# A change to a kernel

A Trainium2 kernel in raw Bass. Each change is traced through the code before it is run; then its result is given, and at the end why.

## The inputs

From the reference program:

~~~python
kernel_name = 'mk_perceiver_d2_seqx_r8_900b1e'
~~~

The reference program's inputs, by name, type and shape:

~~~text
x: float32 [16, 32, 256]
ctx_2048: float32 [16, 512, 256]
mask_BxS2_ik0: int32 [16, 512]
L0_xattn_wq: float32 [256, 256]
L0_xattn_bq: float32 [256]
L0_xattn_wkv: float32 [512, 256]
L0_xattn_bkv: float32 [512]
L0_xattn_wp: float32 [256, 256]
L0_xattn_bp: float32 [256]
L0_attn_Wq: float32 [256, 2048]
L0_attn_Wk: float32 [256, 2048]
L0_attn_Wv: float32 [256, 2048]
L0_attn_Wo: float32 [2048, 256]
L0_attn_lambda_q1: float32 [64]
L0_attn_lambda_k1: float32 [64]
L0_attn_lambda_q2: float32 [64]
L0_attn_lambda_k2: float32 [64]
L0_attn_gn_weight: float32 [2048]
L0_attn_gn_bias: float32 [2048]
L0_ffn_w_gating: float32 [2, 256, 1024]
L0_ffn_w_linear: float32 [1024, 256]
L1_xattn_Wq: float32 [256, 256]
L1_xattn_bq: float32 [256]
L1_xattn_Wk: float32 [256, 256]
L1_xattn_bk: float32 [256]
L1_xattn_Wv: float32 [256, 256]
L1_xattn_bv: float32 [256]
L1_xattn_Wo: float32 [256, 256]
L1_xattn_bo: float32 [256]
L1_xattn_ln_gamma: float32 [256]
L1_xattn_ln_beta: float32 [256]
L1_xattn_residual_scale: float32 []
L1_attn_wq_down: float32 [256, 192]
L1_attn_q_norm_w: float32 [192]
L1_attn_wq_up: float32 [192, 2048]
L1_attn_wq_rope: float32 [192, 1024]
L1_attn_wkv_down: float32 [256, 64]
L1_attn_kv_norm_w: float32 [64]
L1_attn_wkv_up: float32 [64, 4096]
L1_attn_wk_rope: float32 [256, 64]
L1_attn_wo: float32 [2048, 256]
L1_ffn_w_fc: float32 [1024, 256]
L1_ffn_w_proj: float32 [256, 1024]
~~~

## The kernel

This version passes the check below. Parts that the changes do not touch are left out, as marked.

~~~python
import concourse.bass as bass
from concourse import mybir
from contextlib import ExitStack
F32 = mybir.dt.float32
BF16 = mybir.dt.bfloat16
FP8 = mybir.dt.float8e4
I32 = mybir.dt.int32
U32 = mybir.dt.uint32
U16 = mybir.dt.uint16
ALU = mybir.AluOpType
ACT = mybir.ActivationFunctionType
AX = mybir.AxisListType
P = 128
NB = 16
SQ = 32
D = 256
NC = D // P
ROWS = NB * SQ
NT = ROWS // P
BPT = P // SQ
KEYS = 512
KT = KEYS // P
H = 16
DH = D // H
HG = 4
G = H // HG
HP = 2
NP = H // HP
GW = HP * DH
VW = GW + 1
# ... lines 31 to 36 left out
def wait(eng, sem, value):
    if isinstance(value, int) and value <= 0:
        return
    eng.wait_ge(sem, value)
class Chain:
    def __init__(self, eng, sem):
        self.eng, self.sem, self.n = eng, sem, 0
    def link(self, ins):
        self.n += 1
        ins.then_inc(self.sem, 1)
        self.eng.wait_ge(self.sem, self.n)
    def mark(self, ins):
        self.n += 1
        ins.then_inc(self.sem, 1)
# ... lines 51 to 57 left out
    def take(self, shape, dt=F32):
        shape = shape[1:]
        size = {F32: 4, BF16: 2, FP8: 1, I32: 4}[dt]
        n = 1
        for length in shape:
            n *= length
        words = -(-n * size // 4)
        assert self.at + words <= self.words, (self.at, words, self.words)
        v = self.tensor[:, self.at:self.at + words]
        self.at += words
        if dt != F32:
            v = v.bitcast(dt)
        names = "abcd"[:len(shape)]
        if len(shape) == 1:
            return v
        sizes = {names[i]: shape[i] for i in range(1, len(shape))}
        return v.rearrange(f"p ({' '.join(names)}) -> p {' '.join(names)}", **sizes)
PHASE_NAMES = ("x0", "a0", "f0", "x1", "m1", "f1")
SHARED = {
    "stats": (2 * NT,) * 6, "norm": (NT, 0, 0, 0, 0, 0), "var": (1, 1, 1, 2, 1, 1), "rstd": (1, 1, 1, 2, 1, 1),
    "y": (2 * NT, NT, NT, 2 * NT, NT, NT), "yT": (2, 1, 1, 2, 1, 1), "yT_act": (2, 1, 1, 2, 1, 1),
    "yT_dve": (2, 1, 1, 2, 1, 1), "out": (NC,) * 6, "out_act": (1,) * 6, "out_dve": (1,) * 6, "back": (2,) * 6,
}
def front_sems(sem, e, name):
    i = PHASE_NAMES.index(name)
    at = Named(**{k: sum(v[:i]) for k, v in SHARED.items()})
    return Named(at=at, w=sem(f"{name}_weights"), **e.shared)
def front_dve(nc, v, e, s, to_pe=True):
    for t in range(NT):
        nc.vector.bn_stats(e.stats[:, t, :], e.X[:, t, :]).then_inc(s.stats, 1)
    v.wait_ge(s.stats, s.at.stats + NT)
    for t in range(NT):
        nc.vector.bn_aggr(e.mv[:, t, :], e.stats[:, t, :]).then_inc(s.stats, 1)
    v.wait_ge(s.stats, s.at.stats + 2 * NT)
    nc.vector.tensor_scalar(e.ve, e.mv[:, :, 1], EPS, None, ALU.add).then_inc(s.var, 1)
    v.wait_ge(s.rstd, s.at.rstd + 1)
    for t in range(NT):
        nc.vector.tensor_scalar(e.Y[:, t, :], e.X[:, t, :], e.mv[:, t, 0:1], e.rstd[:, t:t + 1],
                                ALU.subtract, ALU.mult).then_inc(s.y if to_pe else s.norm, 1)
def front_pool(nc, g, e, s, n):
    g.wait_ge(s.var, s.at.var + n)
    nc.gpsimd.tensor_tensor(e.rstd, e.ve, e.neghalf, ALU.pow).then_inc(s.rstd, 1)
def qdq_rows(nc, ch, rows, n, q):
    ch.link(nc.vector.tensor_reduce(q.m[:, 0:n], rows, AX.X, ALU.max, apply_absolute_value=True))
    ch.link(nc.vector.tensor_scalar(q.s[:, 0:n], q.m[:, 0:n], 1.0 / 127.0, 1e-8, ALU.mult, ALU.max))
    ch.link(nc.vector.reciprocal(q.r[:, 0:n], q.s[:, 0:n]))
    for i in range(n):
        ch.mark(nc.vector.tensor_scalar(rows[:, i, :], rows[:, i, :], q.r[:, i:i + 1], ROUND, ALU.mult, ALU.add))
    ch.join()
    ch.link(nc.vector.tensor_scalar(rows, rows, ROUND, 127.0, ALU.subtract, ALU.min))
    for i in range(n):
        ch.mark(nc.vector.tensor_scalar(rows[:, i, :], rows[:, i, :], -127.0, q.s[:, i:i + 1], ALU.max, ALU.mult))
    ch.join()
def out_project_pe(nc, pe, e, s, products):
    for f in range(NC):
        for i, (lhsT, rhs) in enumerate(products):
            last = nc.tensor.matmul(e.B[f], lhsT(f), rhs, start=(i == 0), stop=(i == len(products) - 1))
        last.then_inc(s.out, 1)
    pe.wait_ge(s.out_act, s.at.out_act + 1)
    pe.wait_ge(s.out_dve, s.at.out_dve + 1)
    for t in range(NT):
        for f in range(NC):
            last = nc.tensor.transpose(e.B[2 + t // 2][:, (t % 2) * D + f * P:(t % 2) * D + (f + 1) * P],
                                       e.outT[:, f, t * P:(t + 1) * P], e.ident)
        if t % 2:
            last.then_inc(s.back, 1)
def out_act(nc, act, e, s, bias=None, scale=1.0, out=None):
    act.wait_ge(s.out, s.at.out + 1)
    nc.scalar.activation((out or e.outT)[:, 0, :], e.B[0], ACT.Identity,
                         bias=0.0 if bias is None else bias[:, 0:1], scale=scale).then_inc(s.out_act, 1)
def out_dve(nc, v, e, s, bias=None, scale=1.0):
    v.wait_ge(s.out, s.at.out + 2)
    nc.vector.tensor_scalar(e.outT[:, 1, :], e.B[1], scale, 0.0 if bias is None else bias[:, 1:2],
                            ALU.mult, ALU.add).then_inc(s.out_dve, 1)
def residual_dve(nc, v, e, s, ch):
    for t in range(NT):
        if t % 2 == 0:
            v.wait_ge(s.back, s.at.back + t // 2 + 1)
        ch.mark(nc.vector.tensor_tensor(e.X[:, t, :], e.B[2 + t // 2][:, (t % 2) * D:(t % 2 + 1) * D], e.X[:, t, :],
                                        ALU.add))
    ch.join()
def rows_T_pe(nc, pe, e, s, rows, n, banks=(0, 1)):
    for t in range(NT):
        pe.wait_ge(s.y, s.at.y + NT * n + t + 1)
        for c in range(NC):
            last = nc.tensor.transpose(e.B[banks[c]][:, t * P:(t + 1) * P], rows[:, t, c * P:(c + 1) * P], e.ident)
    last.then_inc(s.yT, 1)
    pe.wait_ge(s.yT_act, s.at.yT_act + n + 1)
    pe.wait_ge(s.yT_dve, s.at.yT_dve + n + 1)
class Batch:
    def __init__(self, t, u, width=BPT):
        self.t, self.u, self.width, self.slot = t, u, width, u % 2
    def count(self, k, c):
        return self.t * (self.width * k) + (self.u * k + c)
    def next(self):
        return Batch(self.t, self.u + 1, self.width)
    def prev(self):
        return Batch(self.t, self.u - 1, self.width)
def xattn(nc, e, take, sem, L0, d):
# ... lines 157 to 163 stand in the diff
    s_pv, s_o, s_rc = sem(f"{nm}_pv"), sem(f"{nm}_o"), sem(f"{nm}_rc")
    s_qT, s_qT_act, s_qT_dve = sem(f"{nm}_qT"), sem(f"{nm}_qT_act"), sem(f"{nm}_qT_dve")
    s_wq, s_wT, s_wT_dve = sem(f"{nm}_wqdq"), sem(f"{nm}_wT"), sem(f"{nm}_wT_dve")
    s_kv_in = sem(f"{nm}_wkv_in")
    s_small, s_ones, s_chain = sem(f"{nm}_small"), sem(f"{nm}_ones"), sem(f"{nm}_chain")
    wq, wp = take([P, NC, D]), take([P, NC, D])
    wqT, wpT = (take([P, NC, D]), take([P, NC, D])) if L0 else (wq, wp)
    wkv = take([P, NC, 2 * D])
# ... lines 172 to 179 stand in the diff
    rc = take([P, 4, G])
    if L0:
        q = Named(m=take([P, NT]), s=take([P, NT]), r=take([P, NT]))
        nmx = take([P, HG])
        pr = [take([P, KEYS]) for _ in range(2)]
        pT = [take([P, KT, P]) for _ in range(2)]
    else:
        clip = [take([P, 2, H * SQ]) for _ in range(2)]
        pTk = [[take([P, H * SQ]) for _ in range(KT)] for _ in range(2)]
        maski = take([P, NB, KT], I32)
        m01, mb = take([P, NB, KT]), take([P, NB, KT])
        gam, bet, rs = take([P, D]), take([P, D]), take([P, 1])
        delta = take([P, NT, D])
    B = e.B
    U, S, T, O = (B[0], B[1]), (B[2], B[3], B[4], B[5]), (B[4], B[5]), (B[6], B[7])
    n_weights = 6 if L0 else 10
    def load_ctx(sp, b):
        sp.dma_start(ctxT[b % CB], d.ctxT[b].rearrange("(c p) n -> p c n", p=P)).then_inc(ctx_in[b % CB], 16)
    def sync(sp):
        cols = lambda a: a.rearrange("(c p) n -> p c n", p=P)
        for dst, src in ((wkv[:, :, 0:D], cols(d.wkT)), (wkv[:, :, D:2 * D], cols(d.wvT))):
            sp.dma_start(dst, src).then_inc(s_kv_in, 16)
        load_ctx(sp, 0)
        loads = [(wq, cols(d.wq)), (wp, cols(d.wp)), (bv, d.bv.partition_broadcast(P))]
        loads += [(dst, src.rearrange("(c p) -> p c", p=P)) for dst, src in ((bq, d.bq), (bk, d.bk), (bo, d.bo))]
        if not L0:
            loads += [(maski, d.mask), (gam, d.gamma.partition_broadcast(P)),
                      (bet, d.beta.partition_broadcast(P)), (rs, d.rs.partition_broadcast(P))]
        assert len(loads) == n_weights
        for dst, src in loads:
            sp.dma_start(dst, src, allow_slow_non_contiguous=True).then_inc(s.w, 16)
        for b in range(1, NB):
            if b >= CB:
# ... lines 213 to 219 stand in the diff
        g.wait_ge(s_qT_dve, 1)
        for b in range(NB):
            wait(g, s_scores, 4 * (b - 1))
            for h in range(NC):
                cols = qT[:, h, b * SQ:(b + 1) * SQ]
                nc.gpsimd.tensor_tensor(qbd[b % 2][:, h, :, :], cols.unsqueeze(1).to_broadcast([P, HG, SQ]),
                                        e.headmask.unsqueeze(2).to_broadcast([P, HG, SQ]), ALU.mult).then_inc(s_qbd, 1)
        if not L0:
            front_pool(nc, g, e, s, 2)
# ... lines 229 to 236 stand in the diff
        if i < 2:
            for c in range(NC):
                last = nc.tensor.matmul(bank, wkv[:, c, i * P:(i + 1) * P], x[:, c, :],
                                        start=(c == 0), stop=(c == NC - 1))
        else:
            for kk in range(2):
                k = 2 * (i - 2) + kk
                for c in range(NC):
                    last = nc.tensor.matmul(bank[:, kk * D:(kk + 1) * D], x[:, c, k * P:(k + 1) * P],
                                            wkv[:, c, D:2 * D], start=(c == 0), stop=(c == NC - 1))
        last.then_inc(s_unit, 1)
# ... lines 248 to 273 stand in the diff
    def turn(pe, b, g):
        pe.wait_ge(s_exp, 4 * b + g + 1)
        wait(pe, (s_pT_act, s_pT_dve)[g % 2], 2 * b + g // 2)
        for k in range(KT):
            last = nc.tensor.transpose(T[g % 2][:, k * P:(k + 1) * P], pr[g % 2][:, k * P:(k + 1) * P], e.ident)
        last.then_inc(s_pT, 1)
    def values(pe, b, g):
# ... lines 281 to 341 stand in the diff
            if L0:
                batch_rows_pe(pe, b)
            else:
                batch_cols_pe(pe, b)
        if L0:
            for g in (2, 3):
                turn(pe, NB - 1, g)
            for g in (2, 3):
                values(pe, NB - 1, g)
        rows_T_pe(nc, pe, e, s, orow, 1)
        if L0:
            pe.wait_ge(s_wT_dve, 2)
        out_project_pe(nc, pe, e, s, [(lambda f, c=c: wpT[:, c, f * P:(f + 1) * P], e.yT[:, c, :]) for c in range(NC)])
    def unit_act(act, b, i):
# ... lines 356 to 375 stand in the diff
        nc.scalar.activation(pr[g % 2], S[g % 2], ACT.Exp, bias=nmx[:, g:g + 1]).then_inc(s_exp, 1)
    def exp_cols(act, b, k):
        act.wait_ge(s_mx, 4 * b + k // 2 * 2 + 2)
        if k == 0:
            wait(act, s_pv, 4 * (b - 1))
        nc.scalar.activation(pTk[b % 2][k], clip[k // 2][:, k % 2, :], ACT.Exp, bias=mb[:, b, k:k + 1],
                             scale=m01[:, b, k:k + 1]).then_inc(s_exp, 1)
    def copy_pT_act(act, b, g):
        act.wait_ge(s_pT, 4 * b + g + 1)
        wait(act, s_pv, 4 * b + g - 1)
        nc.scalar.activation(pT[g % 2].rearrange("p k q -> p (k q)"), T[g % 2], ACT.Copy).then_inc(s_pT_act, 1)
    def batch_rows_act(act, b):
# ... lines 388 to 411 stand in the diff
            else:
                batch_cols_act(act, b)
        if L0:
            copy_pT_act(act, NB - 1, 2)
        act.wait_ge(s.yT, s.at.yT + 2)
        nc.scalar.activation(e.yT[:, 0, :], B[0], ACT.Copy).then_inc(s.yT_act, 1)
        if L0:
            out_act(nc, act, e, s, bias=bo)
        else:
            act.wait_ge(s_small, 2)
            out_act(nc, act, e, s, bias=bs, scale=rs[:, 0:1])
    def maximum(v, b, g):
        v.wait_ge(s_scores, 4 * b + g + 1)
        nc.vector.tensor_reduce(nmx[:, g:g + 1], S[g % 2], AX.X, ALU.max, negate=True).then_inc(s_mx, 1)
    def copy_pT_dve(v, b, g):
        v.wait_ge(s_pT, 4 * b + g + 1)
        wait(v, s_pv, 4 * b + g - 1)
        nc.vector.tensor_copy(pT[g % 2].rearrange("p k q -> p (k q)"), T[g % 2]).then_inc(s_pT_dve, 1)
    def clip_cols(v, b, i):
        kp, r = i // 2, i % 2
        v.wait_ge(s_scores, 4 * b + i + 1)
        wait(v, s_exp, 4 * b + 2 * kp - 2)
        dst = clip[kp].rearrange("p k (h r n) -> p (k h) r n", h=NC, r=2)[:, :, r, :]
        nc.vector.tensor_scalar(dst, S[i].rearrange("p (a n) -> p a n", n=P), 50.0, -50.0, ALU.min, ALU.max)\
          .then_inc(s_mx, 1)
    def take_out(v, b):
        v.wait_ge(s_pv, 4 * b + 4)
        o = O[b % 2][:, 0:G * VW].rearrange("p (g w) -> p g w", g=G)
        if L0:
            nc.vector.reciprocal(rc[:, 0, :], o[:, :, GW]).then_inc(s_rc, 1)
            v.wait_ge(s_rc, b + 1)
        else:
            nc.vector.reciprocal(rc[:, 1, :], o[:, :, GW]).then_inc(s_rc, 1)
            v.wait_ge(s_rc, 4 * b + 1)
            nc.vector.tensor_tensor(rc[:, 2, :], o[:, :, GW], rc[:, 1, :], ALU.mult).then_inc(s_rc, 1)
            v.wait_ge(s_rc, 4 * b + 2)
            nc.vector.scalar_tensor_tensor(out=rc[:, 3, :], in0=rc[:, 2, :], scalar=1e-8, in1=o[:, :, GW],
                                           op0=ALU.add, op1=ALU.mult).then_inc(s_rc, 1)
            v.wait_ge(s_rc, 4 * b + 3)
            nc.vector.reciprocal(rc[:, 0, :], rc[:, 3, :]).then_inc(s_rc, 1)
            v.wait_ge(s_rc, 4 * b + 4)
        u, t = b % BPT, b // BPT
        for j in range(HG):
            a, f = 32 * j, slice(j * DH, (j + 1) * DH)
            dst = orow[32 * u:32 * u + 32, t, :].rearrange("p (g f) -> p g f", g=G)
            nc.vector.tensor_tensor(dst[:, :, f], o[a:a + 32, :, (j % HP) * DH:(j % HP + 1) * DH],
                                    rc[a:a + 32, 0, :].unsqueeze(2).to_broadcast([32, G, DH]), ALU.mult)\
              .then_inc(s_o, 1)
    def batch_rows_dve(v, b):
        maximum(v, b, 0)
# ... lines 462 to 479 stand in the diff
        if not L0:
# ... lines 481 to 491 stand in the diff
            ch.link(nc.vector.tensor_scalar(rs, rs, 0.0, 0.3, ALU.max, ALU.min))
        nc.vector.tensor_scalar(bs, bq, DH ** -0.5, None, ALU.mult).then_inc(s_small, 1)
        front_dve(nc, v, e, s, not L0)
        if L0:
# ... lines 496 to 508 stand in the diff
            else:
                batch_cols_dve(v, b)
        if L0:
            copy_pT_dve(v, NB - 1, 3)
            take_out(v, NB - 1)
        v.wait_ge(s_o, 4 * NB)
        if L0:
            for t in range(NT):
                ch.mark(nc.vector.tensor_tensor(orow[:, t, :], orow[:, t, :], bv, ALU.add))
            ch.join()
            qdq_rows(nc, ch, orow, NT, q)
            v.sem_inc(s.y, NT)
        else:
            v.wait_ge(s_qT_act, 1)
            ch.link(nc.vector.tensor_scalar(bs, bo, rs[:, 0:1], None, ALU.mult))
            v.sem_inc(s_small, 1)
            for t in range(NT):
                nc.vector.tensor_tensor(orow[:, t, :], orow[:, t, :], bv, ALU.add).then_inc(s.y, 1)
        v.wait_ge(s.yT, s.at.yT + 2)
        nc.vector.tensor_copy(e.yT[:, 1, :], B[1]).then_inc(s.yT_dve, 1)
        if L0:
            out_dve(nc, v, e, s, bias=bo)
            residual_dve(nc, v, e, s, ch)
        else:
            v.wait_ge(s.out, s.at.out + 2)
            nc.vector.tensor_scalar(e.outT[:, 1, :], B[1], bo[:, 1:2], rs[:, 0:1], ALU.add, ALU.mult).then_inc(s.out_dve, 1)
            v.wait_ge(s.back, s.at.back + 2)
            rows = lambda t: B[2 + t // 2][:, (t % 2) * D:(t % 2 + 1) * D]
            for t in range(NT):
                ch.mark(nc.vector.bn_stats(e.stats[:, t, :], rows(t)))
            ch.join()
            for t in range(NT):
                ch.mark(nc.vector.bn_aggr(e.mv[:, t, :], e.stats[:, t, :]))
            ch.join()
            nc.vector.tensor_scalar(e.ve, e.mv[:, :, 1], EPS, None, ALU.add).then_inc(s.var, 1)
            v.wait_ge(s.rstd, s.at.rstd + 2)
            for t in range(NT):
                ch.mark(nc.vector.tensor_scalar(delta[:, t, :], rows(t), e.mv[:, t, 0:1], e.rstd[:, t:t + 1],
                                                ALU.subtract, ALU.mult))
            ch.join()
            for t in range(NT):
                ch.mark(nc.vector.tensor_tensor(delta[:, t, :], delta[:, t, :], gam, ALU.mult))
            ch.join()
            for t in range(NT):
                ch.mark(nc.vector.tensor_tensor(delta[:, t, :], delta[:, t, :], bet, ALU.add))
            ch.join()
            ch.link(nc.vector.tensor_tensor(e.X, e.X, delta, ALU.add))
    return Named(sync=sync, pool=pool, pe=pe, act=act, dve=dve)
HPI = 2
DA = 64
DV = 2 * DA
LAMBDA_INIT = 0.8
def over_heads(eng, body):
    for u in range(HPI):
        body(Batch(0, u, HPI), u > 0, True)
    with eng.Fori(1, H // HPI - 1) as j:
        for u in range(HPI):
            body(Batch(j, u, HPI), True, True)
    for u in range(HPI):
        body(Batch(H // HPI - 1, u, HPI), True, u < HPI - 1)
def attn(nc, e, take, sem, d):
    s = front_sems(sem, e, "a0")
    w_in = [sem(f"a0_w_in{i}") for i in range(HPI)]
    s_proj, s_qkv = sem("a0_proj"), sem("a0_qkv_act")
    s_scores, s_ext_act, s_ext_dve = sem("a0_scores"), sem("a0_diag_act"), sem("a0_diag_dve")
    s_sub, s_exp, s_soft, s_pT = sem("a0_sub"), sem("a0_exp"), sem("a0_softmax"), sem("a0_pT")
    s_pv, s_gn, s_var, s_rstd, s_norm = (sem(f"a0_{n}") for n in ("pv", "gn", "gn_var", "gn_rstd", "normed"))
    s_turn, s_oT, s_zero, s_lam, s_lamexp, s_gw, s_chain = (
        sem(f"a0_{n}") for n in ("turn", "oT", "zero", "lam_sums", "lam_exp", "gn_affine", "chain"))
    s_pr, s_gn_seen = sem("a0_probs"), sem("a0_gn_seen")
    wq, wk, wv = ([take([P, NC, DV]) for _ in range(HPI)] for _ in range(3))
    wo, oT = take([P, H, D]), take([P, H, ROWS])
    gw, gb = take([P, H]), take([P, H])
    qT, kT, va = ([take([P, ROWS]) for _ in range(HPI)] for _ in range(3))
    sc = [take([P, 2, NT, SQ]) for _ in range(HPI)]
    ex = [take([P, 2, NT, SQ]) for _ in range(HPI)]
    pr = take([P, NT, SQ])
    mx, sm = take([P, 2, NT]), take([P, 2, NT])
    pT = [take([P, NT, P]) for _ in range(HPI)]
    gst, gmv = take([P, NT, 6]), [take([P, NT, 2]) for _ in range(HPI)]
    gve, grs = take([P, NT]), [take([P, NT]) for _ in range(HPI)]
    nrm = [take([P, NT, DV]) for _ in range(HPI)]
    lv, lp, ls, le, nlam = take([P, 4, DA]), take([P, 2, DA]), take([P, 2]), take([P, 2]), take([P, 1])
    B = e.B
# ... lines 593 to 595 left out
    def sync(sp):
        for dst, src in ((gw, d.L0_attn_gn_weight), (gb, d.L0_attn_gn_bias)):
            sp.dma_start(dst, src.rearrange("(h p) -> p h", p=P), allow_slow_non_contiguous=True).then_inc(s.w, 16)
        for i, l in enumerate((d.L0_attn_lambda_q1, d.L0_attn_lambda_q2, d.L0_attn_lambda_k1, d.L0_attn_lambda_k2)):
            sp.dma_start(lv[:, i, :], l.partition_broadcast(P)).then_inc(s.w, 16)
        sp.dma_start(wo, d.L0_attn_Wo.rearrange("(h p) n -> p h n", p=P)).then_inc(s.w, 16)
        def head(h, u):
            for dst, w in ((wq, d.L0_attn_Wq), (wk, d.L0_attn_Wk), (wv, d.L0_attn_Wv)):
# ... lines 604 to 619 left out
    def project(pe, b):
        u = b.slot
        pe.wait_ge(w_in[u], b.t * 48 + (b.u // HPI * 48 + 48))
        for i, w in enumerate((wq, wk)):
            wait(pe, s_qkv, b.count(3, i - 2))
            for c in range(NC):
                last = nc.tensor.matmul(B[i], w[u][:, c, :], e.yT[:, c, :], start=(c == 0), stop=(c == NC - 1))
            last.then_inc(s_proj, 1)
        wait(pe, s_qkv, b.count(3, 0))
        for t in range(NT):
            for c in range(NC):
                last = nc.tensor.matmul(B[2][:, t * P:(t + 1) * P], e.yT[:, c, t * P:(t + 1) * P], wv[u][:, c, :],
                                        start=(c == 0), stop=(c == NC - 1))
        last.then_inc(s_proj, 1)
    def turn(pe, b):
        pe.wait_ge(s_norm, b.count(4, 4))
        wait(pe, s_oT, b.count(1, 0))
        for t in range(NT):
            last = nc.tensor.transpose(B[6][:, t * P:(t + 1) * P], nrm[b.slot][:, t, :], e.ident)
        last.then_inc(s_turn, 1)
    def head_pe(pe, b, has_prev, has_next):
        u = b.slot
        pe.wait_ge(s_qkv, b.count(3, 2))
        wait(pe, s_ext_act, b.count(2, 0))
        wait(pe, s_ext_dve, b.count(2, 0))
        for t in range(NT):
            for c in range(2):
                r = DA * c
                last = nc.tensor.matmul(B[3 + c][:, t * P:(t + 1) * P], qT[u][r:r + DA, t * P:(t + 1) * P],
                                        kT[u][r:r + DA, t * P:(t + 1) * P], start=True, stop=True)
        last.then_inc(s_scores, 1)
# ... lines 651 to 655 left out
        wait(pe, s_norm, b.count(4, -4))
        for t in range(NT):
            last = nc.tensor.matmul(OB[u][:, t * P:(t + 1) * P], pT[u][:, t, :], va[u][:, t * P:(t + 1) * P],
# ... lines 659 to 662 left out
    def pe(pe):
        pe.wait_ge(s.w, 16 * 7)
        rows_T_pe(nc, pe, e, s, e.Y, 0)
# ... lines 666 to 672 left out
    def copy_qkv(act, b):
        for i, dst in enumerate((qT, kT, va)):
            act.wait_ge(s_proj, b.count(3, i + 1))
            nc.scalar.activation(dst[b.slot], B[i], ACT.Copy).then_inc(s_qkv, 1)
    def copy_oT(act, b):
        act.wait_ge(s_turn, b.count(1, 1))
        h = bass.ds(b.count(1, 0), 1)
        nc.scalar.activation(oT[:, h, :].rearrange("p a r -> p (a r)"), B[6], ACT.Identity,
                             bias=gb[:, h], scale=gw[:, h]).then_inc(s_oT, 1)
    def diagonal(eng, op, b, quads, signal):
        eng.wait_ge(s_scores, b.count(1, 1))
# ... lines 684 to 686 left out
    def head_act(act, b, has_prev, has_next):
        wait(act, s_pT, b.count(4, -4))
        diagonal(act, lambda o, i: nc.scalar.activation(o, i, ACT.Copy), b, (0, 1), s_ext_act)
# ... lines 690 to 695 left out
    def act(act):
        act.wait_ge(s.yT, s.at.yT + 1)
        nc.scalar.activation(e.yT[:, 0, :], B[0], ACT.Copy).then_inc(s.yT_act, 1)
# ... lines 699 to 705 left out
    def statistics(v, b):
# ... lines 707 to 711 left out
        v.sem_inc(s_gn_seen, 1)
# ... lines 713 to 715 left out
        wait(v, s_rstd, b.count(1, 0))
        nc.vector.tensor_scalar(gve, gmv[b.slot][:, :, 1], EPS, None, ALU.add).then_inc(s_var, 1)
    def normalise(v, b):
        v.wait_ge(s_rstd, b.count(1, 1))
        wait(v, s_turn, b.count(1, -1))
# ... lines 721 to 723 left out
    def head_dve(v, b, has_prev, has_next):
# ... lines 725 to 736 left out
        nc.vector.tensor_reduce(sm, ex[u], AX.X, ALU.add).then_inc(s_soft, 1)
# ... lines 738 to 744 left out
        nc.vector.tensor_tensor(pr, ex[u][:, 0, :, :], ex[u][:, 1, :, :], ALU.add).then_inc(s_pr, 1)
        v.wait_ge(s_pr, b.count(1, 1))
        wait(v, s_pv, b.count(1, -1))
# ... lines 748 to 752 left out
    def dve(v):
        ch = Chain(v, s_chain)
        v.wait_ge(s.w, 16 * 7)
        ch.link(nc.vector.tensor_tensor(lp, lv[:, 0:2, :], lv[:, 2:4, :], ALU.mult))
        nc.vector.tensor_reduce(ls, lp, AX.X, ALU.add).then_inc(s_lam, 1)
        ch.mark(nc.vector.tensor_scalar(gw, gw, gw_scale, None, ALU.mult))
        ch.link(nc.vector.tensor_scalar(gb, gb, gw_scale, None, ALU.mult))
        v.sem_inc(s_gw, 1)
# ... lines 761 to 764 left out
        v.wait_ge(s.yT, s.at.yT + 1)
        nc.vector.tensor_copy(e.yT[:, 1, :], B[1]).then_inc(s.yT_dve, 1)
        v.wait_ge(s_zero, HPI)
        over_heads(v, lambda b, has_prev, has_next: head_dve(v, b, has_prev, has_next))
        last = Batch(H // HPI - 1, HPI - 1, HPI)
# ... lines 770 to 776 left out
def round_e4m3_f32(nc, ch, z, step, out):
    ch.link(nc.vector.tensor_scalar(step.bitcast(U32), z.bitcast(U32), 0x7F800000, None, ALU.bitwise_and))
    ch.link(nc.vector.tensor_scalar(step, step, E4M3_MIN, E4M3_SHIFT, ALU.max, ALU.mult))
    ch.link(nc.vector.tensor_tensor(z, z, step, ALU.add))
    ch.link(nc.vector.tensor_tensor(out, z, step, ALU.subtract))
def front_T_act(nc, act, e, s, out=None):
    act.wait_ge(s.yT, s.at.yT + 1)
    nc.scalar.activation((e.yT if out is None else out)[:, 0, :], e.B[0], ACT.Copy,
                         saturate=None if out is None else False).then_inc(s.yT_act, 1)
def front_T_dve(nc, v, e, s, out=None):
    v.wait_ge(s.yT, s.at.yT + 1)
    nc.vector.tensor_copy((e.yT if out is None else out)[:, 1, :], e.B[1],
                          saturate=None if out is None else False).then_inc(s.yT_dve, 1)
HID = 1024
HT = HID // P
def ffn0(nc, e, take, sem, d):
# ... lines 793 to 795 left out
    wg, wl = take([P, 2, NC, HID]), take([P, HT, D])
    wg8, wl8 = take([P, 2, NC, HID], FP8), take([P, HT, D], FP8)
    y8 = take([P, NC, ROWS], FP8)
    gb, gl, ub = ([take([P, ROWS], BF16) for _ in range(2)] for _ in range(3))
    acts, step = take([P, HT, ROWS], BF16), take([P, ROWS], BF16)
    shifted = take([P, ROWS])
    rows16 = take([P, NT, D], BF16)
    B = e.B
# ... lines 804 to 808 left out
    def pe(pe):
        rows_T_pe(nc, pe, e, s, e.Y, 0)
        pe.wait_ge(s_w8, 3)
        for h in range(HT):
            for j, (signal, used) in enumerate(((s_gate, s_gate_bf), (s_up, s_up_bf))):
                wait(pe, used, h - 1)
                bank = B[2 + 2 * (h % 2) + j]
                for c in range(NC):
                    last = nc.tensor.matmul(bank, wg8[:, j, c, h * P:(h + 1) * P], y8[:, c, :],
# ... lines 818 to 821 left out
    def act(act):
        act.wait_ge(s.w, 32)
        for j in range(2):
            nc.scalar.activation(wg8[:, j], wg[:, j], ACT.Copy, saturate=False).then_inc(s_w8, 1)
        nc.scalar.activation(wl8, wl, ACT.Copy, saturate=False).then_inc(s_w8, 1)
        front_T_act(nc, act, e, s, y8)
        for h in range(HT):
            act.wait_ge(s_gate, h + 1)
            nc.scalar.activation(gb[h % 2], B[2 + 2 * (h % 2)], ACT.Copy).then_inc(s_gate_bf, 1)
            act.wait_ge(s_gate_bf, h + 1)
            wait(act, s_act, h - 1)
            nc.scalar.activation(gl[h % 2], gb[h % 2], ACT.Gelu_apprx_tanh).then_inc(s_gelu, 1)
        out_act(nc, act, e, s)
    def dve(v):
        ch = Chain(v, s_chain)
        front_dve(nc, v, e, s)
        front_T_dve(nc, v, e, s, y8)
        for h in range(HT):
# ... lines 840 to 847 left out
            ch.link(nc.vector.tensor_tensor(shifted, a, step, ALU.add))
# ... lines 849 to 853 left out
        ch.link(nc.vector.tensor_tensor(e.X, e.X, rows16, ALU.add))
# ... lines 855 to 857 left out
def ffn1(nc, e, take, sem, d):
# ... lines 859 to 861 left out
    wf, wp = take([P, NC, HID]), take([P, HT, D])
    wf8, wp8 = take([P, NC, HID], BF16), take([P, HT, D], BF16)
# ... lines 864 to 866 left out
    relu = [take([P, ROWS]) for _ in range(2)]
    mx, amax, scale, inv, both = take([P, 4]), take([P, 4]), take([P, 4]), take([P, 4]), take([P, 2])
    B = e.B
    X_, F_, P_, H_ = 0, 1, 2, 3
    flat = lambda a: a.rearrange("p a n -> p (a n)")
    def sync(sp):
        sp.dma_start(wf, d.L1_ffn_w_fcT.rearrange("(c p) n -> p c n", p=P)).then_inc(s.w, 16)
        sp.dma_start(wp, d.L1_ffn_w_projT.rearrange("(c p) n -> p c n", p=P)).then_inc(s.w, 16)
# ... lines 875 to 883 left out
    def pe(pe):
        rows_T_pe(nc, pe, e, s, e.Y, 0)
        pe.wait_ge(s_y8, 1)
        for h in range(HT):
            wait(pe, s_relu, h - 1)
# ... lines 889 to 894 left out
    def act(act):
        front_T_act(nc, act, e, s)
        act.wait_ge(s_scale, 1)
        for h in range(HT):
            act.wait_ge(s_h, h + 1)
            wait(act, s_sq, h - 1)
# ... lines 901 to 903 left out
    def dve(v):
        ch = Chain(v, s_chain)
# ... lines 906 to 919 left out
        partition_max(flat(wp), P_)
# ... lines 921 to 924 left out
        quantise(flat(wp), P_, flat(wp8), 2048)
# ... lines 926 to 928 left out
        partition_max(flat(e.yT), X_)
        make_scale(X_, 3)
        nc.vector.tensor_tensor(both[:, 0:1], scale[:, X_:X_ + 1], scale[:, F_:F_ + 1], ALU.mult).then_inc(s_scale, 1)
        quantise(flat(e.yT), X_, flat(y8), 1024)
        v.sem_inc(s_y8, 1)
# ... lines 934 to 941 left out
        v.sem_inc(s_y8, 1)
# ... lines 943 to 952 left out
def mla(nc, e, take, sem, d):
# ... lines 954 to 957 left out
    (s_head_in, s_prep, s_wf, s_qr, s_ql, s_q_act, s_rope, s_scores, s_ext_act, s_ext_dve, s_sub, s_exp, s_soft, s_pr,
# ... lines 959 to 970 left out
    qcT, kT = take([P, 2, ROWS]), take([P, 3, ROWS])
    wr = take([P, 2, H * ROPE])
    wl = take([P, PAIRS, 2, P])
    wvo = take([P, PAIRS, D])
    heads = take([P, H * (QR + 2 * KR + D)])
    part = lambda a, n, w: heads[:, a:a + H * w].rearrange("p (h n) -> p h n", n=w)
    wqu, wuk, wuv, wo = (part(a * H, H, w) for a, w in ((0, QR), (QR, KR), (QR + KR, KR), (QR + 2 * KR, D)))
    oT = heads[:, 0:PAIRS * ROWS].rearrange("p (j r) -> p j r", j=PAIRS)
    ql, qcos, qsin = ([heads[:, (PAIRS + 3 * u + i) * ROWS:(PAIRS + 3 * u + i + 1) * ROWS] for u in range(3)] for i in range(3))
    sc, ex = ([take([P, 2, NT, SQ]) for _ in range(2)] for _ in range(2))
    pr, mx, sm = take([P, 2, NT, SQ]), take([P, 2, NT]), take([P, 2, NT])
    pT = [take([P, 2, NT, P]) for _ in range(2)]
    B = e.B
# ... lines 984 to 1012 left out
    def fold(pe, j):
        wait(pe, s_wf, 3 * j)
# ... lines 1015 to 1020 left out
        for i in range(2):
            h = 2 * j + i
            last = nc.tensor.matmul(FOLD[half(i), 2 * P:2 * P + D], wuv[:, h, :], wo[:, h, :], start=True, stop=True)
        last.then_inc(s_prep, 1)
    def queries_rope(pe, j):
        if j >= PAIRS:
            return
        wait(pe, s_rope, 2 * j)
# ... lines 1029 to 1031 left out
    def queries_lat(pe, j):
# ... lines 1033 to 1035 left out
        wait(pe, s_q_act, j)
        nc.tensor.matmul(QLB, wl[:, j, 0, :], qcT[:, 0, :], start=True, stop=False)
        nc.tensor.matmul(QLB, wl[0:QR1, j, 1, :], qcT[0:QR1, 1, :], start=False, stop=True).then_inc(s_ql, 1)
    def scores(pe, j):
# ... lines 1040 to 1042 left out
        wait(pe, s_ext_act, 2 * (j - 1))
        wait(pe, s_ext_dve, 2 * (j - 1))
        for t in range(NT):
            r = slice(t * P, (t + 1) * P)
            for i, q in enumerate((ql, qcos, qsin)):
                for c in range(2):
                    nc.tensor.matmul(B[3 + 2 * u + c][:, r], q[j % 3][half(c), r], kT[half(c), i, r],
# ... lines 1050 to 1053 left out
        last.then_inc(s_scores, 1)
    def values(pe, j):
        u = j % 2
        pe.wait_ge(s_pT, 4 * j + 4)
        wait(pe, s_oT, j)
# ... lines 1059 to 1063 left out
    def pe(pe):
# ... lines 1065 to 1067 left out
        rows_T_pe(nc, pe, e, s, e.Y, 0, (1, 2))
        pe.wait_ge(s.w, 16 * N_W)
        for t in range(NT):
            for c in range(NC):
                last = nc.tensor.matmul(B[3 + t][:, 0:QR + KR + ROPE], e.yT[:, c, t * P:(t + 1) * P], wd[:, c, :],
# ... lines 1073 to 1077 left out
        for t in range(NT):
            r = slice(t * P, (t + 1) * P)
            nc.tensor.transpose(B[1][:, r], qc[:, t, 0:P], e.ident)
            nc.tensor.transpose(B[2][0:QR1, r], qc[:, t, P:QR], e.ident)
            for i in range(3):
                last = nc.tensor.transpose((B[7], B[3], B[4])[i][:, r], krow[:, i, t, :], e.ident)
# ... lines 1084 to 1101 left out
    def copy_fold(act, j):
        act.wait_ge(s_prep, j + 1)
        nc.scalar.activation(wl[:, j, 0, :], FOLD[:, 0:P], ACT.Copy).then_inc(s_wf, 1)
        nc.scalar.activation(wl[0:QR1, j, 1, :], FOLD[0:QR1, P:2 * P], ACT.Copy).then_inc(s_wf, 1)
        nc.scalar.activation(wvo[:, j, :], FOLD[:, 2 * P:2 * P + D], ACT.Copy).then_inc(s_wf, 1)
    def copy_query(act, j):
# ... lines 1108 to 1110 left out
        wait(act, s_scores, j - 2)
        nc.scalar.activation(ql[j % 3], QLB, ACT.Copy).then_inc(s_q_act, 1)
    def copy_oT(act, j):
        act.wait_ge(s_pv, j + 1)
        nc.scalar.activation(oT[:, j, :], OB, ACT.Identity, scale=vvec).then_inc(s_oT, 1)
    def diagonal(eng, op, j, quads, signal):
        eng.wait_ge(s_scores, j + 1)
# ... lines 1118 to 1121 left out
    def act(act):
        for j in range(3):
            copy_fold(act, j)
        act.wait_ge(s.yT, s.at.yT + 1)
        nc.scalar.activation(e.yT[:, 0, :], B[1], ACT.Copy).then_inc(s.yT_act, 1)
        for t in range(NT):
            act.wait_ge(s_down, t + 1)
            for i, (a, b) in enumerate(((0, QR), (QR, QR + KR))):
# ... lines 1130 to 1134 left out
        nc.scalar.activation(qcT[:, 0, :], B[1], ACT.Identity, scale=qnw[:, 0:1]).then_inc(s_qc_act, 1)
        nc.scalar.activation(kT[:, 0, :], B[7], ACT.Identity, scale=vvec).then_inc(s_kv_act, 1)
        nc.scalar.activation(kT[:, 1, :], B[3], ACT.Copy).then_inc(s_kv_act, 1)
        copy_query(act, 0)
        copy_query(act, 1)
        for j in range(PAIRS):
            wait(act, s_pT, 4 * (j - 1))
            diagonal(act, lambda o, i: nc.scalar.activation(o, i, ACT.Copy), j, (0, 1), s_ext_act)
# ... lines 1143 to 1149 left out
    def rotate(v, j):
# ... lines 1151 to 1153 left out
        wait(v, s_scores, j - 2)
        blocks = lambda x: x.rearrange("p (n q) -> p n q", q=SQ)
        for i, dst in enumerate((qcos, qsin)):
            nc.vector.tensor_tensor(blocks(dst[j % 3]), blocks(QRB), rope[:, i, :].unsqueeze(1).to_broadcast([P, NB, SQ]),
                                    ALU.mult).then_inc(s_rope, 1)
    def softmax(v, j):
# ... lines 1160 to 1170 left out
        nc.vector.tensor_reduce(sm, ex[u], AX.X, ALU.add).then_inc(s_soft, 1)
# ... lines 1172 to 1176 left out
        wait(v, s_pv, j - 1)
# ... lines 1178 to 1181 left out
    def dve(v):
        ch = Chain(v, s_chain)
        front_dve(nc, v, e, s)
        v.wait_ge(s.yT, s.at.yT + 1)
        nc.vector.tensor_copy(e.yT[:, 1, :], B[2]).then_inc(s.yT_dve, 1)
# ... lines 1187 to 1189 left out
        ch.mark(nc.vector.tensor_scalar(ms[:, 0, :], ss[:, 0, :], 1.0 / QR, MLA_EPS, ALU.mult, ALU.add))
        ch.mark(nc.vector.tensor_scalar(ms[:, 1, :], ss[:, 1, :], 1.0 / KR, MLA_EPS, ALU.mult, ALU.add))
        ch.join()
        v.sem_inc(s_ms, 1)
        k1, k2 = (e.psum[:, 3:3 + NT, QR + KR + i * HR:QR + KR + (i + 1) * HR] for i in range(2))
        c, n = (x.unsqueeze(1).to_broadcast([P, NT, HR]) for x in (cosr, sinr))
        for a, x, y, op in ((0, k1, k2, ALU.subtract), (HR, k2, k1, ALU.add)):
# ... lines 1197 to 1213 left out
        v.sem_inc(s_rows, 1)
        v.wait_ge(s_cols, 1)
        nc.vector.tensor_scalar(qcT[0:QR1, 1, :], B[2][0:QR1, :], qnw[0:QR1, 1:2], None, ALU.mult).then_inc(s_qc_dve, 1)
        nc.vector.tensor_copy(kT[:, 2, :], B[4]).then_inc(s_kv_dve, 1)
# ... lines 1218 to 1225 left out
def build(nc, d, out, stages=6):
    with ExitStack() as ctx:
        def sb(name, shape, dt=F32):
            return ctx.enter_context(nc.sbuf_tensor(name, shape, dt))
        def sem(name):
            return ctx.enter_context(nc.semaphore(name))
        psum = ctx.enter_context(nc.psum_tensor("psum", [P, 8, 512], F32))
# ... lines 1233 to 1235 left out
        e = Named(
            X=sb("x_rows", [P, NT, D])[:, :, :], Y=sb("y_rows", [P, NT, D])[:, :, :],
            yT=sb("y_cols", [P, NC, ROWS])[:, :, :], outT=sb("out_cols", [P, NC, ROWS])[:, :, :],
            stats=sb("ln_stats", [P, NT, 6])[:, :, :], mv=sb("ln_mean_var", [P, NT, 2])[:, :, :],
            ve=sb("ln_var_eps", [P, NT])[:, :], rstd=sb("ln_rstd", [P, NT])[:, :],
            neghalf=neghalf[:, 0:NT], neghalf2=neghalf[:, :], ident=sb("ident", [P, P])[:, :],
# ... lines 1242 to 1245 left out
        for i, make in enumerate(PHASES[:stages]):
# ... lines 1247 to 1252 left out
        def _(sp):
            sp.dma_start(e.X, rows(d.x)).then_inc(s_x, 16)
            sp.dma_start(e.ident, d.ident).then_inc(s_const, 16)
            sp.dma_start(e.headmask, d.headmask).then_inc(s_const, 16)
            for i, ph in enumerate(phases):
# ... lines 1258 to 1264 left out
        def _(g):
# ... lines 1266 to 1268 left out
            for i, ph in enumerate(phases):
# ... lines 1270 to 1273 left out
        def _(pe):
            pe.wait_ge(s_const, 32)
            for i, ph in enumerate(phases):
# ... lines 1277 to 1280 left out
        def _(act):
            for i, ph in enumerate(phases):
# ... lines 1283 to 1286 left out
        def _(v):
            v.wait_ge(s_x, 16)
            for i, ph in enumerate(phases):
                ph.dve(v)
                v.sem_inc(done[i], 1)
def phase_x0(nc, e, take, sem, d):
    return xattn(nc, e, take, sem, True, Named(
        wq=d.L0_xattn_wq, wp=d.L0_xattn_wp, wkT=d.L0_wkT, wvT=d.L0_wvT, bq=d.L0_xattn_bq, bk=d.L0_xattn_bkv[0:D],
        bv=d.L0_xattn_bkv[D:2 * D], bo=d.L0_xattn_bp, ctxT=d.ctxT))
def phase_x1(nc, e, take, sem, d):
    return xattn(nc, e, take, sem, False, Named(
        wq=d.L1_xattn_WqT, wp=d.L1_xattn_WoT, wkT=d.L1_xattn_WkT, wvT=d.L1_xattn_WvT, bq=d.L1_xattn_bq,
        bk=d.L1_xattn_bk, bv=d.L1_xattn_bv, bo=d.L1_xattn_bo, ctxT=d.ctxT, mask=d.maskT,
# ... lines 1300 to 1302 left out
def kernel(**inputs):
# ... lines 1304 to 1307 left out
    T = lambda w: np.ascontiguousarray(w.T)
    a["x"] = a["x"].reshape(ROWS, D)
    wkv = a.pop("L0_xattn_wkv")
    a["L0_wkT"], a["L0_wvT"] = T(wkv[:D]), T(wkv[D:])
# ... lines 1312 to 1315 left out
    a["maskT"] = a.pop("mask_BxS2_ik0").reshape(NB, KT, P).transpose(2, 0, 1)
    part = np.arange(P)
    a["ident"] = np.eye(P, dtype=np.float32)
# ... lines 1319 to 1338 left out
    out = nc.dram_tensor("out_x", (ROWS, D), F32, kind="ExternalOutput").ap()
    build(nc, Named(d), out, min(STAGES, len(PHASES)))
    r = run(nc, [arrays], core_ids=[0])
    return r.results[0]["out_x"].reshape(NB, SQ, D)
~~~

## The check

Each version is built for the chip and then run in the instruction-level simulator with its race detector on. The run must end, and the outputs must be finite and agree with the reference within bounds. A version can fail by a data race, a semaphore race, a deadlock, NaN or inf, wrong values, a read of memory that it has not written, or a refusal by the build. The simulator fills memory that was never written with NaN and refuses most reads of bytes that still belong to an earlier tile. The race detector takes semaphore waits and drains, with what follows from them, as order. Queue order serves between TensorE's matmuls and transposes, except in the row-tile case below; on another engine it does not order a compute instruction's write after an earlier compute instruction's read, whatever the distance. It also counts as data races, when nothing orders them, two engines on one PSUM bank and 32-partition quadrant, reads included; two matmuls from different row tiles of one tiling mode into one bank and quadrant; and two Pool instructions in which different Q7 cores both read or both write the same 16 partitions, the cores being counted from each operand's start partition. A wait on an engine's compute instruction covers its earlier compute instructions. Most reads of SBUF or PSUM bytes last written under another tensor's name are refused, padding included.

## Change 1, to the kernel above

~~~diff
--- before.py
+++ after.py
@@ -157,7 +157,9 @@
     nm = "x0" if L0 else "x1"
     s = front_sems(sem, e, nm)
     ctx_in = [sem(f"{nm}_ctx_in{i}") for i in range(CB)]
-    s_unit, s_ev_act, s_ev_dve = sem(f"{nm}_unit"), sem(f"{nm}_unit_act"), sem(f"{nm}_unit_dve")
+    s_unit, s_ev = sem(f"{nm}_unit"), (sem(f"{nm}_unit_out0"), sem(f"{nm}_unit_out1"))
+    KVB = 5 if L0 else 2
+    AHEAD = KVB - 1
     s_qbd, s_scores, s_exp = sem(f"{nm}_qbd"), sem(f"{nm}_scores"), sem(f"{nm}_exp")
     s_mx = sem(f"{nm}_max" if L0 else f"{nm}_clipped")
     s_pT, s_pT_act, s_pT_dve = sem(f"{nm}_pT"), sem(f"{nm}_pT_act"), sem(f"{nm}_pT_dve")
@@ -172,8 +174,8 @@
     bq, bk, bo, bs = take([P, NC]), take([P, NC]), take([P, NC]), take([P, NC])
     bv = take([P, D])
     ctxT = [take([P, NC, KEYS]) for _ in range(CB)]
-    kT = [take([P, NC, KEYS]) for _ in range(2)]
-    va = [take([P, KT, NP, VW]) for _ in range(2)]
+    kT = [take([P, NC, KEYS]) for _ in range(KVB)]
+    va = [take([P, KT, NP, VW]) for _ in range(KVB)]
     qbd = [take([P, NC, HG, SQ]) for _ in range(2)]
     qT = take([P, NC, ROWS])
     orow = take([P, NT, D])
@@ -213,7 +215,7 @@
                 sp.wait_ge(s_unit, 4 * (b - CB + 1))
             load_ctx(sp, b)
     def pool(g):
-        for p in range(2):
+        for p in range(KVB):
             nc.gpsimd.memset(va[p][:, :, :, GW:VW], 1.0).then_inc(s_ones, 1)
         front_pool(nc, g, e, s, 1)
         g.wait_ge(s_qT_act, 1)
@@ -229,8 +231,8 @@
     def unit_pe(pe, b, i):
         if b >= NB:
             return
-        p, bank = b % 2, U[i % 2]
-        wait(pe, (s_ev_act, s_ev_dve)[i % 2], 2 * b + i // 2)
+        bank = U[i % 2]
+        wait(pe, s_ev[i % 2], 2 * b + i // 2)
         if i == 0:
             pe.wait_ge(ctx_in[b % CB], 16 * (b // CB + 1))
         x = ctxT[b % CB]
@@ -248,26 +250,26 @@
     def scores_rows(pe, b, h):
         if h == 0:
             pe.wait_ge(s_qbd, 2 * b + 2)
-            pe.wait_ge(s_ev_act, 2 * b + 1)
+            pe.wait_ge(s_ev[0], 2 * b + 1)
         else:
-            pe.wait_ge(s_ev_dve, 2 * b + 1)
+            pe.wait_ge(s_ev[1], 2 * b + 1)
         wait(pe, s_exp, 4 * b + 2 * h)
         for r in range(2):
             a = slice(64 * r, 64 * r + 64)
             nc.tensor.matmul(S[r], qbd[b % 2][a, h, :, :].rearrange("p j q -> p (j q)"),
-                             kT[b % 2][a, h, :], start=True, stop=True).then_inc(s_scores, 1)
+                             kT[b % KVB][a, h, :], start=True, stop=True).then_inc(s_scores, 1)
     def scores_cols(pe, b, kp):
         if kp == 0:
             pe.wait_ge(s_qbd, 2 * b + 2)
-            pe.wait_ge(s_ev_act, 2 * b + 1)
-            pe.wait_ge(s_ev_dve, 2 * b + 1)
+            pe.wait_ge(s_ev[0], 2 * b + 1)
+            pe.wait_ge(s_ev[1], 2 * b + 1)
         wait(pe, s_mx, 4 * b + 2 * kp - 2)
         for kk in range(2):
             for h in range(NC):
                 for r in range(2):
                     k, a = 2 * kp + kk, slice(64 * r, 64 * r + 64)
                     ins = nc.tensor.matmul(S[2 * kp + r][:, (2 * kk + h) * P:(2 * kk + h + 1) * P],
-                                           kT[b % 2][a, h, k * P:(k + 1) * P],
+                                           kT[b % KVB][a, h, k * P:(k + 1) * P],
                                            qbd[b % 2][a, h, :, :].rearrange("p j q -> p (j q)"), start=True, stop=True)
                     if kk == 1 and h == NC - 1:
                         ins.then_inc(s_scores, 1)
@@ -281,61 +283,74 @@
         if L0:
             pe.wait_ge((s_pT_act, s_pT_dve)[g % 2], 2 * b + g // 2 + 1)
         if g == 0:
-            pe.wait_ge(s_ev_act, 2 * b + 2)
-            pe.wait_ge(s_ev_dve, 2 * b + 2)
-            if b < 2:
-                pe.wait_ge(s_ones, 2)
+            pe.wait_ge(s_ev[0], 2 * b + 2)
+            pe.wait_ge(s_ev[1], 2 * b + 2)
+            if b == 0:
+                pe.wait_ge(s_ones, KVB)
             wait(pe, s_o, 4 * (b - 1))
         for k in range(KT):
             probs = pT[g % 2][:, k, :] if L0 else pTk[b % 2][k][:, g * P:(g + 1) * P]
             for c in range(2):
                 half = slice(64 * c, 64 * c + 64)
                 last = nc.tensor.matmul(O[b % 2][half, g * VW:(g + 1) * VW], probs[:, half],
-                                        va[b % 2][:, k, 2 * g + c, :], start=(k == 0), stop=(k == KT - 1))
+                                        va[b % KVB][:, k, 2 * g + c, :], start=(k == 0), stop=(k == KT - 1))
         last.then_inc(s_pv, 1)
     def batch_rows_pe(pe, b):
         scores_rows(pe, b, 0)
         if b:
             turn(pe, b - 1, 2), turn(pe, b - 1, 3)
-        unit_pe(pe, b + 1, 0)
+        unit_pe(pe, b + AHEAD, 0)
         if b:
             values(pe, b - 1, 2), values(pe, b - 1, 3)
-        unit_pe(pe, b + 1, 1)
+        unit_pe(pe, b + AHEAD, 1)
         turn(pe, b, 0), turn(pe, b, 1)
         scores_rows(pe, b, 1)
-        unit_pe(pe, b + 1, 2)
+        unit_pe(pe, b + AHEAD, 2)
         values(pe, b, 0), values(pe, b, 1)
-        unit_pe(pe, b + 1, 3)
+        unit_pe(pe, b + AHEAD, 3)
     def batch_cols_pe(pe, b):
         scores_cols(pe, b, 0)
-        unit_pe(pe, b + 1, 0)
+        unit_pe(pe, b + AHEAD, 0)
         scores_cols(pe, b, 1)
-        unit_pe(pe, b + 1, 1), unit_pe(pe, b + 1, 2)
+        unit_pe(pe, b + AHEAD, 1), unit_pe(pe, b + AHEAD, 2)
         pe.wait_ge(s_exp, 4 * b + 4)
         for g in range(G):
             values(pe, b, g)
-        unit_pe(pe, b + 1, 3)
+        unit_pe(pe, b + AHEAD, 3)
     def pe(pe):
+        def units(*batches):
+            for b in batches:
+                for i in range(4):
+                    unit_pe(pe, b, i)
+        def turn_weight(i):
+            pe.wait_ge(s_wq, i + 1)
+            for c in range(NC):
+                for o in range(NC):
+                    last = nc.tensor.transpose(B[2 + i][:, c * D + o * P:c * D + (o + 1) * P],
+                                               (wq, wp)[i][:, o, c * P:(c + 1) * P], e.ident)
+            last.then_inc(s_wT, 1)
+        def queries():
+            for f in range(NC):
+                for c in range(NC):
+                    last = nc.tensor.matmul(B[4 + f], wqT[:, c, f * P:(f + 1) * P], e.yT[:, c, :],
+                                            start=(c == 0), stop=(c == NC - 1))
+                last.then_inc(s_qT, 1)
         pe.wait_ge(s_kv_in, 32)
-        for i in range(4):
-            unit_pe(pe, 0, i)
+        units(0)
         pe.wait_ge(s.w, 16 * n_weights)
         if L0:
-            for i, w in enumerate((wq, wp)):
-                pe.wait_ge(s_wq, i + 1)
-                for c in range(NC):
-                    for o in range(NC):
-                        last = nc.tensor.transpose(B[2 + i][:, c * D + o * P:c * D + (o + 1) * P],
-                                                   w[:, o, c * P:(c + 1) * P], e.ident)
-                last.then_inc(s_wT, 1)
-        rows_T_pe(nc, pe, e, s, e.Y, 0, (6, 7))
-        if L0:
+            units(1)
+            turn_weight(0)
+            units(2)
+            rows_T_pe(nc, pe, e, s, e.Y, 0, (6, 7))
             pe.wait_ge(s_wT_dve, 1)
-        for f in range(NC):
-            for c in range(NC):
-                last = nc.tensor.matmul(B[4 + f], wqT[:, c, f * P:(f + 1) * P], e.yT[:, c, :],
-                                        start=(c == 0), stop=(c == NC - 1))
-            last.then_inc(s_qT, 1)
+            queries()
+            turn_weight(1)
+            units(3)
+            pe.wait_ge(s_wT_dve, 2)
+        else:
+            rows_T_pe(nc, pe, e, s, e.Y, 0, (6, 7))
+            queries()
         pe.wait_ge(s_qT_act, 1)
         pe.wait_ge(s_qT_dve, 1)
         for b in range(NB):
@@ -356,20 +371,22 @@
         if b >= NB:
             return
         act.wait_ge(s_unit, 4 * b + i + 1)
-        if i == 0:
-            ins = nc.scalar.activation(kT[b % 2][:, 0, :], U[0], ACT.Identity, bias=bk[:, 0:1])
+        if i < 2:
+            ins = nc.scalar.activation(kT[b % KVB][:, i, :], U[i % 2], ACT.Identity, bias=bk[:, i:i + 1])
         else:
-            ins = nc.scalar.activation(va[b % 2][:, 0:2, :, 0:GW], U[0].rearrange("p (k g w) -> p k g w", k=2, g=NP), ACT.Copy)
-        ins.then_inc(s_ev_act, 1)
+            ins = nc.scalar.activation(va[b % KVB][:, 2 * i - 4:2 * i - 2, :, 0:GW],
+                                       U[i % 2].rearrange("p (k g w) -> p k g w", k=2, g=NP), ACT.Copy)
+        ins.then_inc(s_ev[i % 2], 1)
     def unit_dve(v, b, i):
         if b >= NB:
             return
         v.wait_ge(s_unit, 4 * b + i + 1)
-        if i == 1:
-            ins = nc.vector.tensor_scalar(kT[b % 2][:, 1, :], U[1], bk[:, 1:2], None, ALU.add)
+        if i < 2:
+            ins = nc.vector.tensor_scalar(kT[b % KVB][:, i, :], U[i % 2], bk[:, i:i + 1], None, ALU.add)
         else:
-            ins = nc.vector.tensor_copy(va[b % 2][:, 2:4, :, 0:GW], U[1].rearrange("p (k g w) -> p k g w", k=2, g=NP))
-        ins.then_inc(s_ev_dve, 1)
+            ins = nc.vector.tensor_copy(va[b % KVB][:, 2 * i - 4:2 * i - 2, :, 0:GW],
+                                        U[i % 2].rearrange("p (k g w) -> p k g w", k=2, g=NP))
+        ins.then_inc(s_ev[i % 2], 1)
     def exp_rows(act, b, g):
         act.wait_ge(s_mx, 4 * b + g + 1)
         wait(act, s_pT, 4 * b + g - 1)
@@ -388,24 +405,30 @@
         if b:
             copy_pT_act(act, b - 1, 2)
         exp_rows(act, b, 0), exp_rows(act, b, 1)
-        unit_act(act, b + 1, 0)
+        unit_act(act, b + AHEAD, 0)
         copy_pT_act(act, b, 0)
         exp_rows(act, b, 2), exp_rows(act, b, 3)
-        unit_act(act, b + 1, 2)
+        unit_act(act, b + AHEAD, 2)
     def batch_cols_act(act, b):
         exp_cols(act, b, 0), exp_cols(act, b, 1)
-        unit_act(act, b + 1, 0)
+        unit_act(act, b + AHEAD, 0)
         exp_cols(act, b, 2), exp_cols(act, b, 3)
-        unit_act(act, b + 1, 2)
+        unit_act(act, b + AHEAD, 2)
     def act(act):
         act.wait_ge(s.w, 16 * n_weights)
-        for i in (0, 2):
-            unit_act(act, 0, i)
+        for b in (range(3) if L0 else ()):
+            for i in range(4):
+                unit_act(act, b, i)
+        if not L0:
+            unit_act(act, 0, 0), unit_act(act, 0, 2)
         act.wait_ge(s.yT, s.at.yT + 1)
         nc.scalar.activation(e.yT[:, 0, :], B[6], ACT.Copy).then_inc(s.yT_act, 1)
         act.wait_ge(s_qT, 1)
         act.wait_ge(s_small, 1)
         nc.scalar.activation(qT[:, 0, :], B[4], ACT.Identity, bias=bs[:, 0:1], scale=DH ** -0.5).then_inc(s_qT_act, 1)
+        if L0:
+            for i in range(4):
+                unit_act(act, 3, i)
         for b in range(NB):
             if L0:
                 batch_rows_act(act, b)
@@ -462,18 +485,18 @@
         if b:
             copy_pT_dve(v, b - 1, 3)
         maximum(v, b, 1)
-        unit_dve(v, b + 1, 1)
+        unit_dve(v, b + AHEAD, 1)
         if b:
             take_out(v, b - 1)
         copy_pT_dve(v, b, 1)
         maximum(v, b, 2), maximum(v, b, 3)
-        unit_dve(v, b + 1, 3)
+        unit_dve(v, b + AHEAD, 3)
     def batch_cols_dve(v, b):
         clip_cols(v, b, 0), clip_cols(v, b, 1)
         clip_cols(v, b, 2), clip_cols(v, b, 3)
-        unit_dve(v, b + 1, 1)
+        unit_dve(v, b + AHEAD, 1)
         take_out(v, b)
-        unit_dve(v, b + 1, 3)
+        unit_dve(v, b + AHEAD, 3)
     def dve(v):
         ch = Chain(v, s_chain)
         v.wait_ge(s.w, 16 * n_weights)
@@ -481,11 +504,8 @@
             for i in (1, 3):
                 unit_dve(v, 0, i)
         if L0:
-            for w in (wq, wp):
-                qdq_rows(nc, ch, w, NC, q)
-                v.sem_inc(s_wq, 1)
-            for i in (1, 3):
-                unit_dve(v, 0, i)
+            qdq_rows(nc, ch, wq, NC, q)
+            v.sem_inc(s_wq, 1)
         else:
             ch.link(nc.vector.tensor_scalar(m01, maski, 0.5, None, ALU.is_gt))
             ch.link(nc.vector.tensor_scalar(mb, m01, 50.0, -50.0, ALU.mult, ALU.add))
@@ -496,13 +516,17 @@
             v.wait_ge(s.norm, s.at.norm + NT)
             qdq_rows(nc, ch, e.Y, NT, q)
             v.sem_inc(s.y, NT)
-            for i, wT in enumerate((wqT, wpT)):
-                v.wait_ge(s_wT, i + 1)
-                nc.vector.tensor_copy(wT.rearrange("p c n -> p (c n)"), B[2 + i]).then_inc(s_wT_dve, 1)
+            v.wait_ge(s_wT, 1)
+            nc.vector.tensor_copy(wqT.rearrange("p c n -> p (c n)"), B[2]).then_inc(s_wT_dve, 1)
+            qdq_rows(nc, ch, wp, NC, q)
+            v.sem_inc(s_wq, 1)
         v.wait_ge(s.yT, s.at.yT + 1)
         nc.vector.tensor_copy(e.yT[:, 1, :], B[7]).then_inc(s.yT_dve, 1)
         v.wait_ge(s_qT, 2)
         nc.vector.tensor_scalar(qT[:, 1, :], B[5], bq[:, 1:2], DH ** -0.5, ALU.add, ALU.mult).then_inc(s_qT_dve, 1)
+        if L0:
+            v.wait_ge(s_wT, 2)
+            nc.vector.tensor_copy(wpT.rearrange("p c n -> p (c n)"), B[3]).then_inc(s_wT_dve, 1)
         for b in range(NB):
             if L0:
                 batch_rows_dve(v, b)
~~~

### Trace

1. Hunks in order.
 - Semaphores: `s_ev_act`/`s_ev_dve` become the pair `s_ev`, chosen by unit parity. `KVB` is 5 (x0) or 2 (x1), and `AHEAD = KVB - 1`.
 - Buffers: `kT` and `va` get KVB slots.
 - Pool: KVB memsets of the ones column.
 - `unit_pe`: waits on `s_ev[i % 2]`, banks B[0]/B[1].
 - Scores and values: index `b % KVB`; `s_ones` is waited once for KVB.
 - Batch bodies: produce unit `b + AHEAD`.
 - PE prologue: units 0 to 3 are interleaved with `turn_weight`, row transposes and `queries`.
 - `unit_act`/`unit_dve`: accept any i.
 - ACT prologue: in x0 it evicts all units of batches 0 to 3.
 - DVE prologue: in x0 it evicts none, and `wp` is quantised after the `wqT` copy.

2. Who increments `s_ev`? In x0, ACT increments both entries for batches 0 to 3, giving 8 on each. In the loop `unit_act(b + 4, 0/2)` raises `s_ev[0]`, while `unit_dve(b + 4, 1/3)` raises `s_ev[1]`. So `s_ev[1]` has two producers. Can a DVE increment land while an ACT one is pending? The first DVE one follows `v.wait_ge(s_unit, 18)`. PE issues that unit only after `wait(pe, s_ev[1], 8)`, which needs all eight ACT increments. The handover is ordered. In x1, parity and engine coincide: 0 and 2 on ACT, 1 and 3 on DVE, with batch 0 odd units under the retained `if not L0`.

3. Bank reuse of B[0]/B[1].
 - Unit (0,0) and (0,1) wait for nothing; (0,2) waits `s_ev[0] >= 1`; (0,3) waits `s_ev[1] >= 1`.
 - (1,0) waits 2, (3,3) waits 7, (4,1) waits 8, and (15,3) waits 31.
 - Each value equals the number of earlier evictions of that bank, so no PE write meets an ACT or DVE read there. Two evictions of one bank cannot overlap either, since a PE write lies between.

4. Can the x0 prologue deadlock?
 - PE: units(0), `s.w`, units(1), `turn_weight(0)` needing `s_wq` 1, units(2), rows into B[6]/B[7], `s_wT_dve` 1, queries, `turn_weight(1)` needing `s_wq` 2, units(3), `s_wT_dve` 2.
 - ACT: after `s.w`, twelve evictions in s_unit order 1 to 12, then `s.yT`, `s_qT` 1, `s_small`, then units 13 to 16.
 - DVE: quantises `wq`, inc `s_wq` to 1, `s_small`, the front with its Pool power, quantises Y and raises `s.y`, waits `s_wT` 1, copies B[2], quantises `wp`, inc to 2, waits `s.yT`, copies B[7], waits `s_qT` 2, waits `s_wT` 2, copies B[3].
 - Matching them: `s_wT` 1 needs only units 0 and 1, which ACT drains on its own. `s.yT` needs `s.y`, raised before DVE's `s_wT` wait. `s_wq` 2 does not need `s.yT`. `s_qT` 2 precedes `turn_weight(1)` on PE, and DVE has already raised `s_wq` to 2. Units(3) wait on `s_ev` at 6 and 7; ACT supplies these after `s_qT` 1 and `s_small`. There is no cycle.

5. Do the context loads allow four batches ahead? `sp` waits `s_unit >= 4 * (b - CB + 1)` before loading b. That needs only finished units of batch b - CB, and PE waits on `ctx_in[b % CB]` at `16 * (b // CB + 1)`. With CB at 2, load 3 waits for 8, reached after units(1). Any positive CB works, as no unit of batch b is needed for its own load.

6. Prologue PSUM. B[2] is written by `turn_weight(0)` and read by the DVE copy; the first later write is `scores_rows(0,0)`, after `s_wT_dve` 1. B[3] is copied before PE passes `s_wT_dve` 2, so S[1] is safe. B[4]/B[5] (queries) are released by `s_qT_act`/`s_qT_dve` before T is written. B[6]/B[7] are released by the waits ending `rows_T_pe`.

7. Is a K/V slot overwritten while in use? At batch b, unit b+4 uses slot (b+4) % 5 = (b-1) % 5.
 - Unit 0 and unit 1 overwrite `kT` halves 0 and 1. Both score sets of b-1 were issued in the previous trip.
 - Units 2 and 3 overwrite `va`. `values(b-1,2)` and `(b-1,3)` are issued before `unit_pe(b + AHEAD, 1)`.
 - The evicting engine waits on `s_unit`, attached to a later matmul. The Trainium skill's TensorE page says matmuls start and complete in program order, so the earlier readers have finished. For b=1 the slot is 0, for b=11 (unit 15) it is slot 0 again, read last by batch 10. From b=12 all engines return early.

8. Are the written values visible to PE? `scores_rows(b,0)` waits `s_ev[0] >= 2b+1` and half 1 waits `s_ev[1] >= 2b+1`; `values` waits 2b+2 on both. For batch 4 these are 9 and 10: exactly units (4,0/1) and (4,2/3), given the ordered handover. The ones column, elements GW:VW, is written once per slot and evictions touch only 0:GW. `pe.wait_ge(s_ones, KVB)` at b=0 covers all five slots for every later batch on that queue; Pool raises it before waiting for anything of this phase.

9. The loop's waits across engines. DVE's `unit_dve(b+4, 1)` waits for a unit issued after `values(b-1,2/3)`, whose `pT` copies come from ACT's first actions and from DVE's `copy_pT_dve(b-1,3)` just before. The interleaving is otherwise the earlier one, with a shifted unit index. No new dependence appears.

10. Operands of new evictions. `unit_act` i=1 writes `kT[...][:, 1, :]` with `bk[:, 1:2]`, loaded under `s.w`. i=3 writes `va` rows 2:4 from a [P,2,8,32] view of B[1]. Shapes agree with 512 columns, and ACT may read PSUM and write SBUF. `wp` is quantised with the same `q` scratch through completed chain links; PE reads `wp` only after `s_wq` 2, and `wpT` has its copy before the output projection.

11. Space. Three extra `kT` slots add 12288 bytes, and three `va` slots of 4 * 8 * 33 * 4 = 4224 bytes add 12672, so 24960 bytes in x0. x0 then takes about 72 KiB plus 4 KiB per CB, against about 66 KiB plus the same for x1. The arena size and CB lie in left-out lines, so the total cannot be formed. The attention phase, with a 32 KiB `oT`, 16 KiB `wo` and the rest, already comes near 80 KiB, which makes the growth plausible.

12. Weighing. The riskiest new access is the eviction into slot (b-1) % 5 together with the shared `s_ev[1]`. It closes through `wait(pe, s_ev[i % 2], 2 * b + i // 2)` and the evictor's `s_unit` wait. The one item left open is the unseen arena limit. The forecast is that the version passes.

Verdict before the run: it passes the check (chance of passing: 85 in 100).

### Result

The version passed the check.

## Why change 1 passed

A near version failed with a data race:

~~~text
PsumBankConflict: PSUM bank conflict (core 0): DVE READ(psum) and the earlier PE WRITE(psum) both use PSUM bank 3, partitions 0-31, and nothing orders them: the earlier instruction is PE instruction #70 and engine DVE is only synchronized with PE instructions through #68.
Prior Instruction I-476 :  PE Matmult out=[dt.float32@psum_set+1536:[[4096, 128], [1, 512]]] in=[dt.float32@arena0_set+1702408:[[26500, 64], [1, 512]], dt.float32@arena0_set+1712808:[[26500, 64], [1, 128]]] start_tensor_calc=True stop_tensor_calc=True tile_size=(64, 128) tile_position=(64, 0)  update:S[x0_scores]++1
[cut]
~~~

From that version to this one:

~~~diff
--- before.py
+++ after.py
@@ -346,6 +346,7 @@
             pe.wait_ge(s_wT_dve, 1)
             queries()
+            turn_weight(1)
             units(3)
-            turn_weight(1)
+            pe.wait_ge(s_wT_dve, 2)
         else:
             rows_T_pe(nc, pe, e, s, e.Y, 0, (6, 7))
~~~

The riskiest place is bank 3. `turn_weight(1)` transposes `wp` into `B[3]`, DVE later copies `B[3]` to `wpT`, and `scores_rows(0, 0)` writes `S[1]`, which is the same `B[3]`. The loop's entry waits do not cover that copy: DVE signals `s_qT_dve` before it reaches `v.wait_ge(s_wT, 2)` and the copy. The line that orders it is `pe.wait_ge(s_wT_dve, 2)` in the L0 prologue, ahead of the first scores.

The near version lacks that wait there; its PE next waits for value 2 only before `out_project_pe`. Its message names PE #70, a matmul at `psum_set+1536` (bank 3), with tile position (64, 0) and an `x0_scores` increment: the `r = 1` score matmul. DVE is synchronized only through #68, likely the last transpose of `turn_weight(1)`, whose `s_wT` increment releases the copy. The DVE read is likely that copy. Moving `turn_weight(1)` ahead of `units(3)` alone adds no order.

The rule is the stated check and the Trainium skill's PSUM page: two engines on one bank and quadrant must be ordered. Elsewhere, `wait(pe, s_ev[i % 2], 2 * b + i // 2)` keeps banks 0 and 1 safe and orders the handover of `s_ev[1]` from ACT to DVE.

On a chip. No chip run of this version is shown, and a pass in the simulator leaves that open.

The trace in hindsight. The forecast was right. Step 6 decided it: it names `s_wT_dve` 2 as what makes `S[1]` safe in bank 3. Step 12 ranks the `(b-1) % 5` slots and `s_ev[1]` as riskiest, while the near run failed on bank 3.

Step 4 is false in one detail: "Units(3) wait on `s_ev` at 6 and 7; ACT supplies these after `s_qT` 1 and `s_small`". Value 6 on each semaphore comes from the first twelve evictions, three batches of two per parity, before those waits; only 7 comes after them. The absence of a deadlock still holds.

Step 11 left the arena limit open and rested on left-out lines; the pass settles that it fits. Step 5 used CB at 2 as a guess. Neither touches the cause.

To carry over. When a PSUM-to-SBUF copy is moved later in a prologue, check that the engine that next writes that bank waits for the copy itself, since an earlier signal from the copying engine does not cover it.
